# A change to a kernel

A Trainium2 kernel in raw Bass. Each change is traced through the code before it is run; then its result is given, and at the end why.

## The inputs

From the reference program:

~~~python
kernel_name = 'mk_decoder_preln_d1_seqx_r8_1d733e'
~~~

The reference program's inputs, by name, type and shape:

~~~text
x: float32 [32, 128, 128]
ctx_1024: float32 [32, 128, 128]
L0_attn_W_attn: float32 [384, 128]
L0_attn_W_proj: float32 [128, 128]
L0_attn_lora_attn_A: float32 [128, 64]
L0_attn_lora_attn_B: float32 [64, 384]
L0_attn_lora_proj_A: float32 [128, 64]
L0_attn_lora_proj_B: float32 [64, 128]
L0_attn_bn_gamma: float32 [384]
L0_attn_bn_beta: float32 [384]
L0_xattn_Wq: float32 [128, 8]
L0_xattn_bq: float32 [8]
L0_xattn_Wout: float32 [128, 128]
L0_xattn_bout: float32 [128]
L0_ffn_W1: float32 [128, 512]
L0_ffn_b1: float32 [512]
L0_ffn_quantum_phases: float32 [512]
L0_ffn_quantum_weights_real: float32 [512]
L0_ffn_quantum_weights_imag: float32 [512]
L0_ffn_W2: float32 [512, 128]
L0_ffn_b2: float32 [128]
~~~

## The kernel

This version passes the check below.

~~~python
import math
from contextlib import ExitStack
import numpy as np
import concourse.bass as bass
from concourse import mybir
FP32 = mybir.dt.float32
BF16 = mybir.dt.bfloat16
INT32 = mybir.dt.int32
ALU = mybir.AluOpType
ACT = mybir.ActivationFunctionType
AX = mybir.AxisListType
B, T, C = 32, 128, 128
G = 4
NG = B // G
W = G * T
RANK = 64
HD = 8
BH = B * HD
F = 512
FC = F // 128
EPS = 1e-5
K_TOP = int(2 * math.log(256))
TWO_PI = 2.0 * math.pi
PI_A = 6.28125
PI_B = float(np.float32(np.round((TWO_PI - PI_A) * 2**21) / 2**21))
PI_C = TWO_PI - PI_A - PI_B
ROUND = 1.5 * 2.0**23
INSIDE = 1.0 - 1e-6
FLT_MAX = 3.4028234663852886e38
MASKED = -1e30
PADDING, TAKEN = -2e38, -3e38
NV = 18
V_GAMMA, V_BETA, V_THETA, V_REAL, V_IMAG = 0, 3, 6, 10, 14
R_BOUT, R_B2, R_BQ, R_B1 = 0, C, 2 * C, 2 * C + HD
NR = R_B1 + F
LAG = 4
NCH = NG * FC
HB, OB = (1, 2, 3, 6), (5, 7)
POOL_C = 2
NHID = 4
NACT = 6
(T_TURN, T_ANGLE, T_ROUND, T_RED, T_SIN, T_SINH, T_COS, T_MIX, T_KAPPA) = range(9)
def decoder_layer(nc, x, ctx_in, w_attn, w_proj, a_attn, b_attn, a_proj, b_proj, gamma, beta,
                  wq, bq, wout, bout, w1, b1, theta, w_real, w_imag, w2, b2, cos_t, sin_t, out):
    es = ExitStack()
    with es:
        def sb(name, shape, dt=FP32):
            return es.enter_context(nc.sbuf_tensor(name, shape, dt))
        def sem(name):
            return es.enter_context(nc.semaphore(name))
        xs = sb("xs", [T, B, C])
        cs = sb("cs", [T, B, C])
        xn = sb("xn", [T, B, C + 1])
        xnT = sb("xnT", [C, B, T])
        cT = sb("cT", [C, 2, W])
        ident = sb("ident", [128, 128])
        identb = sb("identb", [128, 128], BF16)
        maskb = sb("maskb", [T, T], BF16)
        cosm = sb("cosm", [T, T])
        sinm = sb("sinm", [T, T])
        ones = sb("ones", [128, 128])
        half = sb("half", [128, B])
        vrow = sb("vrow", [NV, 128])
        vcol = sb("vcol", [128, NV])
        rrow = sb("rrow", [1, NR])
        inv128 = sb("inv128", [1, 128])
        negmean = sb("negmean", [128, 128])
        bc = sb("bc", [128, R_B1])
        wa = sb("wa", [128, 3, C])
        lo_a = sb("lo_a", [128, RANK])
        lo_b = sb("lo_b", [RANK, 3 * C])
        lp_a = sb("lp_a", [128, RANK])
        lp_b = sb("lp_b", [RANK, C])
        spread = sb("spread", [RANK, 3, 3 * C])
        lp_aT = sb("lp_aT", [RANK, 128])
        wp = sb("wp", [C, C])
        wmpT = sb("wmpT", [C, C])
        woT = sb("woT", [C, C])
        wm = sb("wm", [128, 3, C])
        wsum = sb("wsum", [128, 3])
        wmT = sb("wmT", [C, 3, C])
        gram = sb("gram", [C, C + 1])
        tg = sb("tg", [C, 3, C])
        q2 = sb("q2", [128, 3])
        mu = sb("mu", [128, 3])
        bn = sb("bn", [128, 6, 3])
        w3 = sb("w3", [128, 3, C])
        mqk = sb("mqk", [C, C])
        wvo = sb("wvo", [C, C])
        st = sb("st", [T, B, 6])
        mv = sb("mv", [T, B, 2])
        ve = sb("ve", [T, B])
        rstd = sb("rstd", [T, B])
        mr = sb("mr", [T, B])
        shift = sb("shift", [T, B])
        gT = sb("gT", [C, 2, W])
        p = sb("p", [T, 2, G, T])
        negmax = sb("negmax", [T, B])
        rowsum = sb("rowsum", [T, B])
        rinv = sb("rinv", [T, B])
        pT = sb("pT", [T, 2, W])
        yT = sb("yT", [C, 2, W])
        ln = sb("ln", [T, 2, G, C])
        lnT = sb("lnT", [C, 2, W])
        wqs = sb("wqs", [C, HD])
        wouts = sb("wouts", [T, C])
        kv = sb("kv", [T, BH])
        q = sb("q", [T, BH])
        kh = sb("kh", [T, 2, BH])
        kx = sb("kx", [T, 2, BH])
        junk = sb("junk", [128, 512])
        junk2 = sb("junk2", [128, 512])
        pw = sb("pw", [T, 2])
        pwb = sb("pwb", [T, 2, T])
        cw = sb("cw", [T, T + 8])
        cw2 = sb("cw2", [T, T + 8])
        cw3 = sb("cw3", [T, T + 8])
        top = sb("top", [T, 16])
        nmx = sb("nmx", [T, 1])
        ex = sb("ex", [T, T])
        sel = sb("sel", [T, T])
        ew = sb("ew", [T, T])
        wsm = sb("wsm", [T, 6])
        wf = sb("wf", [T, 2, C])
        ab = sb("ab", [T, 4, C])
        z = sb("z", [T, C])
        w1s = sb("w1s", [C, F])
        w1p = sb("w1p", [C, F])
        w2s = sb("w2s", [128, FC, C])
        th = sb("th", [128, 9, FC])
        turn = sb("turn", [128, 2, W], INT32)
        ang = sb("ang", [128, 2, W])
        sn = sb("sn", [128, 2, W])
        hid = sb("hid", [128, NHID, W])
        act_f = sb("act_f", [128, NACT, W])
        outs = sb("outs", [T, 2, G, C])
        bank = [es.enter_context(nc.psum_tensor(f"bank{i}", [128, 512], FP32)) for i in range(8)]
        x_in = [sem(f"x_in{g}") for g in range(NG)]
        c_in = [sem(f"c_in{g}") for g in range(NG)]
        attn_w_in, vec_in, proj_w_in, cross_w_in, rows_in, dft_in, w1_in, w2_in = (
            sem(n) for n in ("attn_w_in", "vec_in", "proj_w_in", "cross_w_in", "rows_in", "dft_in", "w1_in", "w2_in"))
        out_sent = [sem("out_sent0"), sem("out_sent1")]
        (consts_set, small_tposed, vec_tposed, lora_spread, vec_copied, lora_prod, wm_ready, wm_tposed, wmT_copied,
         wmpT_done, wmpT_copied, woT_done, woT_copied, bias_spread, bias_copied, gram_done, gram_copied,
         tg_done, bn_var, bn_rstd, w3_ready, mqk_done, mqk_copied, wf_done, wf_copied, kv_ready, kspec_done,
         kspec_copied, w1_mean, w1_ready, theta_ready, sines_done, kappa_ready, q_ready, qspec_done,
         power_ready, corr_done, corr_copied, top_ready, lag_exp, zspec_ready, z_done, z_copied) = (
            sem(n) for n in (
                "consts_set", "small_tposed", "vec_tposed", "lora_spread", "vec_copied", "lora_prod", "wm_ready", "wm_tposed",
                "wmT_copied", "wmpT_done", "wmpT_copied", "woT_done", "woT_copied", "bias_spread", "bias_copied",
                "gram_done", "gram_copied", "tg_done", "bn_var", "bn_rstd", "w3_ready", "mqk_done", "mqk_copied",
                "wf_done", "wf_copied", "kv_ready", "kspec_done", "kspec_copied", "w1_mean", "w1_ready",
                "theta_ready", "sines_done", "kappa_ready", "q_ready", "qspec_done", "power_ready", "corr_done",
                "corr_copied", "top_ready", "lag_exp", "zspec_ready", "z_done", "z_copied"))
        pool_seq = sem("pool_seq")
        dve_seq = sem("dve_seq")
        stats = sem("stats")
        scaled = sem("scaled")
        normed = sem("normed")
        normed_a = sem("normed_a")
        tposed = sem("tposed")
        tcopied = sem("tcopied")
        resid = sem("resid")
        biased = sem("biased")
        (ct_done, ct_copied, k_done, g_done, g_copied, s_done, max_done, pt_done, pt_copied, yt_done, yt_copied,
         y_done, q_done, r_done, o_done) = (
            sem(n) for n in ("ct_done", "ct_copied", "k_done", "g_done", "g_copied", "s_done", "max_done",
                             "pt_done", "pt_copied", "yt_done", "yt_copied", "y_done", "q_done", "r_done", "o_done"))
        v_repeated = sem("v_repeated")
        exp_done = sem("exp_done")
        h_done, turn_done, ang_done, sin_done, hid_done, down_done = (
            sem(n) for n in ("h_done", "turn_done", "ang_done", "sin_done", "hid_done", "down_done"))
        relu_a_done, relu_p_done = sem("relu_a_done"), sem("relu_p_done")
        block = es.enter_context(nc.Block())
        def grp(t, g):
            return t[:, g * G:(g + 1) * G, :]
        def flat(ap):
            return ap.rearrange("p a b -> p (a b)")
        def wait_relu(eng, k):
            if k % FC == POOL_C:
                eng.wait_ge(relu_p_done, k // FC + 1)
            else:
                eng.wait_ge(relu_a_done, k // FC * (FC - 1) + k % FC + (k % FC < POOL_C))
        @block.sync
        def _(sp):
            for g in range(NG):
                sp.dma_start(grp(xs, g), x[g * G:(g + 1) * G].rearrange("b t c -> t b c")).then_inc(x_in[g], 16)
            for g in range(NG):
                sp.dma_start(grp(cs, g), ctx_in[g * G:(g + 1) * G].rearrange("b t c -> t b c")).then_inc(c_in[g], 16)
            sp.dma_start(w1s[:, :], w1).then_inc(w1_in, 16)
            sp.dma_start(rrow[0:1, R_B1:NR], b1.unsqueeze(0)).then_inc(w1_in, 16)
            sp.dma_start(w2s[:, :, :], w2.rearrange("(f p) d -> p f d", p=128)).then_inc(w2_in, 16)
            for g in range(NG):
                sp.wait_ge(o_done, g + 1)
                sp.dma_start(out[g * G:(g + 1) * G].rearrange("b t c -> t b c"),
                             outs[:, g % 2, :, :]).then_inc(out_sent[g % 2], 16)
            sp.wait_ge(out_sent[0], 16 * (NG // 2))
            sp.wait_ge(out_sent[1], 16 * (NG // 2))
        @block.gpsimd
        def _(pool):
            seq = [0]
            def after(ins):
                seq[0] += 1
                ins.then_inc(pool_seq, 1)
                pool.wait_ge(pool_seq, seq[0])
            pool.memset(ident[:, :], 0.0).then_inc(pool_seq, 1)
            pool.memset(maskb[:, :], 0.0).then_inc(pool_seq, 1)
            seq[0] += 2
            pool.wait_ge(pool_seq, seq[0])
            after(pool.affine_select(out=ident[:, :], in_=ident[:, :], compare_op=ALU.not_equal, fill=1.0,
                                     base=0, pattern=[[-1, 128]], channel_multiplier=1))
            pool.affine_select(out=maskb[:, :], in_=maskb[:, :], compare_op=ALU.is_ge, fill=MASKED,
                               base=0, pattern=[[-1, 128]], channel_multiplier=1).then_inc(consts_set, 1)
            pool.tensor_copy(identb[:, :], ident[:, :]).then_inc(consts_set, 1)
            pool.memset(ones[:, :], 1.0).then_inc(consts_set, 1)
            pool.memset(inv128[:, :], 1.0 / 128).then_inc(consts_set, 1)
            pool.memset(negmean[:, :], -1.0 / 128).then_inc(consts_set, 1)
            pool.memset(xn[:, :, C:C + 1], 1.0).then_inc(consts_set, 1)
            after(pool.memset(half[:, :], -0.5))
            for at, n, src in ((V_GAMMA, 3, gamma), (V_BETA, 3, beta), (V_THETA, FC, theta),
                               (V_REAL, FC, w_real), (V_IMAG, FC, w_imag)):
                pool.dma_start(vrow[at:at + n, :], src.rearrange("(n p) -> n p", p=128)).then_inc(vec_in, 16)
            for at, n, src in ((R_BOUT, C, bout), (R_B2, C, b2), (R_BQ, HD, bq)):
                pool.dma_start(rrow[0:1, at:at + n], src.unsqueeze(0)).then_inc(rows_in, 16)
            def scale_group(n, g, add):
                a, b = g * G, (g + 1) * G
                pool.wait_ge(stats, n * NG + g + 1)
                after(pool.tensor_scalar(ve[:, a:b], mv[:, a:b, 1], EPS, 1.0, ALU.add, ALU.mult))
                after(pool.tensor_tensor(rstd[:, a:b], ve[:, a:b], half[:, a:b], ALU.pow))
                after(pool.tensor_tensor(mr[:, a:b], mv[:, a:b, 0], rstd[:, a:b], ALU.mult))
                return pool.tensor_scalar(shift[:, a:b], mr[:, a:b], -1.0, add, ALU.mult, ALU.add)
            def norm_group(n, g, add):
                after(scale_group(n, g, add))
                if g >= 2 or n == 2:
                    pool.wait_ge(tposed, n * NG + g - 1)
                for j in range(G):
                    b = g * G + j
                    ins = pool.tensor_scalar(ln[:, g % 2, j, :], xs[:, b, :], rstd[:, b:b + 1], shift[:, b:b + 1],
                                             ALU.mult, ALU.add)
                ins.then_inc(normed, 1)
            def add_bias(n, g, at):
                pool.wait_ge(normed, n * NG + g + 1)
                row = bc[:, at:at + C].unsqueeze(1).broadcast_to([128, G, C])
                pool.tensor_tensor(grp(xs, g), grp(xs, g), row, ALU.add).then_inc(biased, 1)
            for g in range(NG):
                scale_group(0, g, 1.0).then_inc(scaled, 1)
            pool.wait_ge(bn_var, 1)
            pool.tensor_tensor(bn[:, 1, :], bn[:, 0, :], half[:, 0:3], ALU.pow).then_inc(bn_rstd, 1)
            pool.wait_ge(bias_copied, 1)
            for g in range(NG):
                norm_group(1, g, 0.0)
                add_bias(1, g, R_BOUT)
            def relu(k):
                pool.wait_ge(hid_done, k + 1)
                if k >= NACT:
                    pool.wait_ge(down_done, k - NACT + 1)
                pool.tensor_scalar(act_f[:, k % NACT, :], hid[:, k % NHID, :], FLT_MAX, 0.0, ALU.min,
                                   ALU.max).then_inc(relu_p_done, 1)
            for g in (0, 1):
                norm_group(2, g, 1.0)
                add_bias(2, g, R_B2)
            for k in range(NCH):
                g, c = divmod(k, FC)
                if c == POOL_C:
                    relu(k)
                if c == 1 and g + 2 < NG:
                    norm_group(2, g + 2, 1.0)
                if c == 2 and g + 2 < NG:
                    add_bias(2, g + 2, R_B2)
        @block.scalar
        def _(act):
            def load(sem_, dst, src):
                act.dma_start(dst, src).then_inc(sem_, 16)
            load(attn_w_in, lo_a[:, :], a_attn)
            load(attn_w_in, lp_a[:, :], a_proj)
            load(attn_w_in, lo_b[:, :], b_attn)
            load(attn_w_in, wa[:, :, :], w_attn.rearrange("(n p) c -> p n c", p=128))
            load(proj_w_in, wp[:, :], w_proj)
            load(proj_w_in, lp_b[:, :], b_proj)
            load(cross_w_in, wqs[:, :], wq)
            load(dft_in, cosm[:, :], cos_t)
            load(dft_in, sinm[:, :], sin_t)
            load(dft_in, wouts[:, :], wout)
            def copy(dst, src, scale=1.0):
                return act.activation(dst, src, ACT.Copy, scale=scale)
            def copy_xT(g):
                act.wait_ge(tposed, g + 1)
                copy(flat(grp(xnT, g)), bank[1 + g % 2][:, :]).then_inc(tcopied, 1)
            def copy_cT(g):
                act.wait_ge(ct_done, g + 1)
                if g >= 2:
                    act.wait_ge(k_done, g - 1)
                copy(cT[:, g % 2, :], bank[3 + g % 2][:, :]).then_inc(ct_copied, 1)
            def norm0(g):
                act.wait_ge(scaled, g + 1)
                for j in range(G // 2):
                    b = g * G + j
                    ins = act.activation(xn[:, b, 0:C], xs[:, b, :], ACT.Identity, scale=rstd[:, b:b + 1],
                                         bias=shift[:, b:b + 1])
                ins.then_inc(normed_a, 1)
            norm0(0)
            for g in range(NG):
                if g + 1 < NG:
                    norm0(g + 1)
                copy_xT(g)
                if g == 1:
                    act.wait_ge(wmpT_done, 1)
                    copy(wmpT[:, :], bank[3][:, 0:C]).then_inc(wmpT_copied, 1)
                if g == 4:
                    act.wait_ge(wm_tposed, 1)
                    copy(flat(wmT[:, :, :]), bank[7][:, 0:3 * C]).then_inc(wmT_copied, 1)
                if g == 5:
                    act.wait_ge(woT_done, 1)
                    copy(woT[:, :], bank[3][:, C:2 * C]).then_inc(woT_copied, 1)
                if g == 6:
                    act.wait_ge(bias_spread, 1)
                    copy(bc[:, :], bank[7][:, 0:R_B1]).then_inc(bias_copied, 1)
            act.wait_ge(gram_done, 1)
            copy(gram[:, :], bank[0][:, 0:C + 1], scale=1.0 / (B * T)).then_inc(gram_copied, 1)
            for g in range(4):
                copy_cT(g)
            act.wait_ge(theta_ready, 1)
            act.activation(th[:, T_SIN, :], th[:, T_ANGLE, :], ACT.Sin)
            act.activation(th[:, T_SINH, :], th[:, T_ANGLE, :], ACT.Sin, scale=0.5).then_inc(sines_done, 1)
            act.wait_ge(wf_done, 1)
            copy(flat(wf[:, :, :]), bank[7][:, 0:2 * C]).then_inc(wf_copied, 1)
            act.wait_ge(mqk_done, 1)
            copy(mqk[:, :], bank[6][:, 0:C], scale=float(C) ** -0.5)
            copy(wvo[:, :], bank[6][:, C:2 * C]).then_inc(mqk_copied, 1)
            for g in range(4, NG):
                copy_cT(g)
            def copy_g(g):
                act.wait_ge(g_done, g + 1)
                if g >= 2:
                    act.wait_ge(s_done, g - 1)
                copy(gT[:, g % 2, :], bank[1][:, :]).then_inc(g_copied, 1)
            def copy_pT(g):
                act.wait_ge(pt_done, g + 1)
                if g >= 2:
                    act.wait_ge(yt_done, g - 1)
                copy(pT[:, g % 2, :], bank[4][:, :]).then_inc(pt_copied, 1)
            def exps(g, js):
                act.wait_ge(max_done, g + 1)
                if g >= 2:
                    act.wait_ge(pt_done, g - 1)
                for j in js:
                    b = g * G + j
                    act.activation(p[:, g % 2, j, :], bank[2 + g % 2][:, j * T:(j + 1) * T], ACT.Exp,
                                   bias=negmax[:, b:b + 1], accum_out=rowsum[:, b:b + 1]).then_inc(exp_done, 1)
            def copy_lnT(n, g):
                act.wait_ge(tposed, n * NG + g + 1)
                if n == 1 and g >= 2:
                    act.wait_ge(q_done, g - 1)
                if n == 2:
                    act.wait_ge(q_done, NG) if g < 2 else act.wait_ge(h_done, (g - 1) * FC)
                copy(lnT[:, g % 2, :], bank[0][:, :]).then_inc(tcopied, 1)
            copy_g(0)
            for k in range(NG + 3):
                if 1 <= k <= NG:
                    copy_pT(k - 1)
                if k < NG:
                    exps(k, (0, 1))
                if k + 1 < NG:
                    copy_g(k + 1)
                if k < NG:
                    exps(k, (2, 3))
                if 3 <= k:
                    copy_lnT(1, k - 3)
            act.wait_ge(top_ready, 1)
            act.activation(ex[:, :], cw[:, 0:T], ACT.Exp, bias=nmx[:, 0:1]).then_inc(lag_exp, 1)
            act.wait_ge(z_done, 1)
            copy(z[:, :], bank[3][:, 0:C]).then_inc(z_copied, 1)
            def turns(k):
                act.wait_ge(h_done, k + 1)
                if k >= 2:
                    act.wait_ge(ang_done, k - 1)
                act.activation(turn[:, k % 2, :], bank[HB[k % 4]][:, :], ACT.Identity, scale=0.1 / TWO_PI,
                               bias=th[:, T_TURN, k % FC:k % FC + 1]).then_inc(turn_done, 1)
            def sine(k):
                act.wait_ge(ang_done, k + 1)
                if k >= 2:
                    act.wait_ge(hid_done, k - 1)
                act.activation(sn[:, k % 2, :], ang[:, k % 2, :], ACT.Sin, scale=TWO_PI * INSIDE,
                               bias=th[:, T_ANGLE, k % FC:k % FC + 1]).then_inc(sin_done, 1)
            def relu(k):
                act.wait_ge(hid_done, k + 1)
                if k >= NACT:
                    act.wait_ge(down_done, k - NACT + 1)
                act.activation(act_f[:, k % NACT, :], hid[:, k % NHID, :], ACT.Relu).then_inc(relu_a_done, 1)
            copy_lnT(2, 0)
            for k in range(NCH + 2):
                if k < NCH:
                    turns(k)
                if 1 <= k <= NCH:
                    sine(k - 1)
                if k >= 2 and (k - 2) % FC != POOL_C:
                    relu(k - 2)
                if k % FC == 2 and k // FC + 1 < NG:
                    copy_lnT(2, k // FC + 1)
        @block.vector
        def _(dve):
            seq = [0]
            def after(ins):
                seq[0] += 1
                ins.then_inc(dve_seq, 1)
                dve.wait_ge(dve_seq, seq[0])
            def copy(dst, src):
                return dve.tensor_copy(dst, src)
            def group_stats(g):
                for j in range(G):
                    ins = dve.bn_stats(st[:, g * G + j, :], xs[:, g * G + j, :])
                after(ins)
                for j in range(G):
                    ins = dve.bn_aggr(mv[:, g * G + j, :], st[:, g * G + j, :])
                ins.then_inc(stats, 1)
            def norm0(g):
                dve.wait_ge(scaled, g + 1)
                for j in range(G // 2, G):
                    b = g * G + j
                    ins = dve.tensor_scalar(xn[:, b, 0:C], xs[:, b, :], rstd[:, b:b + 1], shift[:, b:b + 1],
                                            ALU.mult, ALU.add)
                ins.then_inc(normed, 1)
            def spread_lora():
                dve.wait_ge(small_tposed, 1)
                for j in range(3):
                    copy(spread[:, j, :].rearrange("r (i k) -> r i k", k=3)[:, :, j], bank[6][0:RANK, 0:128])
                copy(lp_aT[:, :], bank[6][0:RANK, 128:256]).then_inc(lora_spread, 1)
            def copy_vectors():
                dve.wait_ge(vec_tposed, 1)
                copy(vcol[:, :], bank[6][:, 256:256 + NV]).then_inc(vec_copied, 1)
            def centre_weights():
                dve.wait_ge(lora_prod, 1)
                after(dve.tensor_tensor(flat(wm[:, :, :]), bank[7][:, 0:3 * C], flat(wa[:, :, :]), ALU.add))
                after(dve.reduce_sum(wsum[:, :], wm[:, :, :], AX.X))
                after(dve.tensor_scalar(wsum[:, :], wsum[:, :], 1.0 / C, None, ALU.mult))
                for n in range(3):
                    ins = dve.tensor_scalar(wm[:, n, :], wm[:, n, :], wsum[:, n:n + 1], None, ALU.subtract)
                ins.then_inc(wm_ready, 1)
            def col(i):
                return th[:, i, :]
            def reduce_theta():
                theta_c = vcol[:, V_THETA:V_THETA + FC]
                dve.wait_ge(vec_copied, 1)
                after(dve.tensor_scalar(col(T_ROUND), theta_c, 1.0 / TWO_PI, ROUND, ALU.mult, ALU.add))
                after(dve.tensor_scalar(col(T_ROUND), col(T_ROUND), ROUND, None, ALU.subtract))
                after(dve.scalar_tensor_tensor(col(T_RED), col(T_ROUND), -PI_A, theta_c, ALU.mult, ALU.add))
                after(dve.scalar_tensor_tensor(col(T_RED), col(T_ROUND), -PI_B, col(T_RED), ALU.mult, ALU.add))
                after(dve.scalar_tensor_tensor(col(T_RED), col(T_ROUND), -PI_C, col(T_RED), ALU.mult, ALU.add))
                dve.tensor_scalar(col(T_TURN), col(T_RED), 1.0 / TWO_PI, None, ALU.mult)
                dve.tensor_scalar(col(T_ANGLE), col(T_RED), INSIDE, None, ALU.mult).then_inc(theta_ready, 1)
            def make_kappa():
                wr, wi = vcol[:, V_REAL:V_REAL + FC], vcol[:, V_IMAG:V_IMAG + FC]
                dve.wait_ge(sines_done, 1)
                after(dve.tensor_tensor(col(T_COS), col(T_SINH), col(T_SINH), ALU.mult))
                after(dve.tensor_scalar(col(T_COS), col(T_COS), -2.0, 1.0, ALU.mult, ALU.add))
                after(dve.tensor_tensor(col(T_COS), col(T_COS), wr, ALU.mult))
                after(dve.tensor_tensor(col(T_MIX), col(T_SIN), wi, ALU.mult))
                after(dve.tensor_tensor(col(T_MIX), col(T_MIX), col(T_COS), ALU.add))
                after(dve.tensor_tensor(col(T_MIX), col(T_MIX), wi, ALU.mult))
                dve.tensor_scalar(col(T_KAPPA), col(T_MIX), 0.1, None, ALU.mult).then_inc(kappa_ready, 1)
            dve.memset(spread[:, :, :], 0.0)
            for g in range(NG):
                dve.wait_ge(x_in[g], 16)
                group_stats(g)
                if g >= 2:
                    norm0(g - 2)
                if g == 3:
                    spread_lora()
                if g == 6:
                    centre_weights()
            norm0(NG - 2)
            norm0(NG - 1)
            copy_vectors()
            reduce_theta()
            dve.wait_ge(tg_done, 1)
            copy(mu[:, :], bank[6][:, 0:3 * (C + 1)].rearrange("p (n c) -> p n c", n=3)[:, :, C])
            for n in range(3):
                ins = dve.tensor_tensor_reduce(out=tg[:, n, :], in0=bank[6][:, n * (C + 1):n * (C + 1) + C],
                                               in1=wm[:, n, :], scale=1.0, scalar=0.0, op0=ALU.mult, op1=ALU.add,
                                               accum_out=q2[:, n:n + 1])
            after(ins)
            after(dve.tensor_tensor(bn[:, 2, :], mu[:, :], mu[:, :], ALU.mult))
            dve.scalar_tensor_tensor(bn[:, 0, :], q2[:, :], EPS, bn[:, 2, :], ALU.add,
                                     ALU.subtract).then_inc(bn_var, 1)
            dve.wait_ge(bn_rstd, 1)
            after(dve.tensor_tensor(bn[:, 3, :], bn[:, 1, :], vcol[:, V_GAMMA:V_GAMMA + 3], ALU.mult))
            after(dve.tensor_tensor(bn[:, 4, :], bn[:, 3, :], mu[:, :], ALU.mult))
            after(dve.tensor_tensor(bn[:, 4, :], vcol[:, V_BETA:V_BETA + 3], bn[:, 4, :], ALU.subtract))
            after(dve.tensor_scalar(bn[:, 4, :], bn[:, 4, :], 1.0 / C, None, ALU.mult))
            for n in range(3):
                ins = dve.tensor_scalar(w3[:, n, :], wm[:, n, :], bn[:, 3, n:n + 1], bn[:, 4, n:n + 1],
                                        ALU.mult, ALU.add)
            ins.then_inc(w3_ready, 1)
            make_kappa()
            bqb = bc[:, R_BQ:R_BQ + HD].unsqueeze(1).broadcast_to([128, B, HD])
            def heads(ap):
                return ap.rearrange("p (b h) -> p b h", h=HD)
            dve.wait_ge(k_done, NG)
            dve.wait_ge(bias_copied, 1)
            dve.tensor_tensor(heads(kv[:, :]), heads(bank[5][:, 0:BH]), bqb, ALU.add).then_inc(kv_ready, 1)
            def row_max(g):
                dve.wait_ge(s_done, g + 1)
                dve.tensor_reduce(negmax[:, g * G:(g + 1) * G],
                                  bank[2 + g % 2][:, :].rearrange("p (b t) -> p b t", b=G),
                                  AX.X, ALU.max, negate=True).then_inc(max_done, 1)
            def add_y(g):
                dve.wait_ge(exp_done, (g + 1) * G)
                after(dve.reciprocal(rinv[:, g * G:(g + 1) * G], rowsum[:, g * G:(g + 1) * G]))
                dve.wait_ge(y_done, g + 1)
                for j in range(G):
                    b = g * G + j
                    ins = dve.scalar_tensor_tensor(xs[:, b, :], bank[7][:, j * C:(j + 1) * C], rinv[:, b:b + 1],
                                                   xs[:, b, :], ALU.mult, ALU.add)
                ins.then_inc(resid, 1)
            def copy_yT(g):
                dve.wait_ge(yt_done, g + 1)
                if g >= 2:
                    dve.wait_ge(y_done, g - 1)
                copy(yT[:, g % 2, :], bank[6][:, :]).then_inc(yt_copied, 1)
            def repeat_v(g):
                dve.tensor_copy(grp(cs, g).rearrange("p b (r h) -> p b r h", h=HD),
                                kv[:, g * G * HD:(g + 1) * G * HD].rearrange("p (b h) -> p b h", h=HD)
                                .unsqueeze(2).broadcast_to([T, G, T // HD, HD])).then_inc(v_repeated, 1)
            dve.wait_ge(kv_ready, 1)
            for k in range(NG + 2):
                if 2 <= k:
                    add_y(k - 2)
                if k < NG:
                    row_max(k)
                    repeat_v(k)
                if 2 <= k:
                    dve.wait_ge(resid, k - 1)
                    group_stats(k - 2)
                if 1 <= k <= NG:
                    copy_yT(k - 1)
                if k == 1:
                    dve.wait_ge(kspec_done, 1)
                    copy(flat(kh[:, :, :]), bank[0][:, :])
                    copy(kx[:, 0, :], bank[0][:, BH:2 * BH])
                    dve.tensor_scalar(kx[:, 1, :], bank[0][:, 0:BH], -1.0, None, ALU.mult).then_inc(kspec_copied, 1)
                if k == 2:
                    dve.wait_ge(w1_mean, 1)
                    dve.tensor_tensor(w1p[:, :], bank[0][:, :], w1s[:, :], ALU.add).then_inc(w1_ready, 1)
            dve.wait_ge(q_done, NG)
            dve.tensor_tensor(heads(q[:, :]), heads(bank[5][:, 0:BH]), bqb, ALU.add).then_inc(q_ready, 1)
            dve.wait_ge(qspec_done, 1)
            dve.tensor_tensor_reduce(out=junk[:, :], in0=bank[1][:, :], in1=flat(kh[:, :, :]), scale=1.0, scalar=0.0,
                                     op0=ALU.mult, op1=ALU.add, accum_out=pw[:, 0:1])
            after(dve.tensor_tensor_reduce(out=junk2[:, :], in0=bank[1][:, :], in1=flat(kx[:, :, :]), scale=1.0,
                                           scalar=0.0, op0=ALU.mult, op1=ALU.add, accum_out=pw[:, 1:2]))
            dve.tensor_scalar(pwb[:, 0, :], ones[:, :], pw[:, 0:1], 1.0 / (T * BH), ALU.mult, ALU.mult)
            dve.tensor_scalar(pwb[:, 1, :], ones[:, :], pw[:, 1:2], -1.0 / (T * BH), ALU.mult,
                              ALU.mult).then_inc(power_ready, 1)
            dve.memset(cw[:, T:T + 8], PADDING)
            dve.wait_ge(corr_done, 1)
            copy(cw[:, 0:T], bank[2][:, 0:T]).then_inc(corr_copied, 1)
            dve.wait_ge(corr_copied, 1)
            after(dve.max(top[:, 0:8], cw[:, :]))
            dve.tensor_scalar(nmx[:, :], top[:, 0:1], -1.0, None, ALU.mult).then_inc(top_ready, 1)
            after(dve.match_replace(cw2[:, :], top[:, 0:8], cw[:, :], TAKEN))
            after(dve.max(top[:, 8:16], cw2[:, :]))
            after(dve.memset(top[:, K_TOP:16], PADDING))
            after(dve.match_replace(cw3[:, :], top[:, 8:16], cw2[:, :], TAKEN))
            after(dve.tensor_scalar(sel[:, :], cw3[:, 0:T], TAKEN, None, ALU.is_equal))
            dve.wait_ge(lag_exp, 1)
            after(dve.tensor_tensor_reduce(out=ew[:, :], in0=ex[:, :], in1=sel[:, :], scale=1.0, scalar=0.0,
                                           op0=ALU.mult, op1=ALU.add, accum_out=wsm[:, 0:1]))
            dve.tensor_tensor_reduce(out=junk[:, 0:T], in0=ew[:, :], in1=cosm[:, :], scale=1.0, scalar=0.0,
                                     op0=ALU.mult, op1=ALU.add, accum_out=wsm[:, 1:2])
            dve.tensor_tensor_reduce(out=junk2[:, 0:T], in0=ew[:, :], in1=sinm[:, :], scale=1.0, scalar=0.0,
                                     op0=ALU.mult, op1=ALU.add, accum_out=wsm[:, 2:3])
            after(dve.reciprocal(wsm[:, 3:4], wsm[:, 0:1]))
            after(dve.tensor_scalar(wsm[:, 4:6], wsm[:, 1:3], wsm[:, 3:4], 1.0 / T, ALU.mult, ALU.mult))
            dve.wait_ge(wf_copied, 1)
            dve.tensor_scalar(ab[:, 0, :], wf[:, 1, :], wsm[:, 5:6], None, ALU.mult)
            after(dve.tensor_scalar(ab[:, 1, :], wf[:, 0, :], wsm[:, 5:6], None, ALU.mult))
            dve.scalar_tensor_tensor(ab[:, 2, :], wf[:, 0, :], wsm[:, 4:5], ab[:, 0, :], ALU.mult, ALU.subtract)
            dve.scalar_tensor_tensor(ab[:, 3, :], wf[:, 1, :], wsm[:, 4:5], ab[:, 1, :], ALU.mult,
                                     ALU.add).then_inc(zspec_ready, 1)
            def add_cross(g):
                dve.wait_ge(r_done, g + 1)
                dve.wait_ge(biased, g + 1)
                dve.tensor_tensor(flat(grp(xs, g)), bank[4][:, :], flat(grp(xs, g)), ALU.add).then_inc(resid, 1)
                dve.wait_ge(resid, NG + g + 1)
                group_stats(g)
            def angle(k):
                dve.wait_ge(turn_done, k + 1)
                if k >= 2:
                    dve.wait_ge(sin_done, k - 1)
                dve.scalar_tensor_tensor(ang[:, k % 2, :], bank[HB[k % 4]][:, :], 0.1 / TWO_PI, turn[:, k % 2, :],
                                         ALU.mult, ALU.subtract).then_inc(ang_done, 1)
            def hidden(k):
                dve.wait_ge(sin_done, k + 1)
                if k >= NHID:
                    wait_relu(dve, k - NHID)
                c = k % FC
                dve.scalar_tensor_tensor(hid[:, k % NHID, :], sn[:, k % 2, :], th[:, T_KAPPA, c:c + 1],
                                         bank[HB[k % 4]][:, :], ALU.mult, ALU.add).then_inc(hid_done, 1)
            def output(g):
                dve.wait_ge(down_done, (g + 1) * FC)
                dve.wait_ge(biased, NG + g + 1)
                if g >= 2:
                    dve.wait_ge(out_sent[g % 2], 16 * (g // 2))
                dve.tensor_tensor(flat(outs[:, g % 2, :, :]), bank[OB[g % 2]][:, :], flat(grp(xs, g)),
                                  ALU.add).then_inc(o_done, 1)
            dve.wait_ge(kappa_ready, 1)
            add_cross(0)
            add_cross(1)
            for k in range(NCH + LAG + 2):
                if k < NCH:
                    angle(k)
                if 1 <= k <= NCH:
                    hidden(k - 1)
                if k % FC == 0 and k // FC + 2 < NG:
                    add_cross(k // FC + 2)
                if k >= LAG + FC and (k - LAG) % FC == 1:
                    output((k - LAG) // FC - 1)
        @block.tensor
        def _(pe):
            def mm(dst, lhsT, rhs, start=True, stop=True, **kw):
                return pe.matmul(dst, lhsT, rhs, start=start, stop=stop, **kw)
            def tr(dst, src, n=128):
                return pe.transpose(dst, src, ident[0:n, 0:n])
            def small_transposes():
                pe.wait_ge(attn_w_in, 64)
                tr(bank[6][0:RANK, 0:128], lo_a[:, :])
                tr(bank[6][0:RANK, 128:256], lp_a[:, :]).then_inc(small_tposed, 1)
            def vec_transposes():
                pe.wait_ge(vec_in, 80)
                pe.wait_ge(lora_spread, 1)
                tr(bank[6][:, 256:256 + NV], vrow[:, :], NV).then_inc(vec_tposed, 1)
            def lora_product():
                pe.wait_ge(lora_spread, 1)
                for n in range(3):
                    for j in range(3):
                        ins = mm(bank[7][:, n * C:(n + 1) * C], spread[:, j, n * 128:(n + 1) * 128],
                                 lo_b[:, j * C:(j + 1) * C], start=j == 0, stop=j == 2)
                ins.then_inc(lora_prod, 1)
                pe.wait_ge(proj_w_in, 32)
                mm(bank[3][:, 0:C], lp_b[:, :], lp_aT[:, :], stop=False)
                mm(bank[3][:, 0:C], wp[:, :], ident[:, :], start=False).then_inc(wmpT_done, 1)
            def wm_transposes():
                pe.wait_ge(wm_ready, 1)
                for n in range(3):
                    ins = tr(bank[7][:, n * C:(n + 1) * C], wm[:, n, :])
                ins.then_inc(wm_tposed, 1)
                pe.wait_ge(wmpT_copied, 1)
                mm(bank[3][:, C:2 * C], wp[:, :], wmpT[:, :]).then_inc(woT_done, 1)
            def spread_biases():
                pe.wait_ge(rows_in, 48)
                pe.wait_ge(wmT_copied, 1)
                mm(bank[7][:, 0:R_B1], ones[0:1, :], rrow[0:1, 0:R_B1]).then_inc(bias_spread, 1)
            def ctx_transpose(g):
                pe.wait_ge(c_in[g], 16)
                if g == 0:
                    pe.wait_ge(woT_copied, 1)
                if g >= 2:
                    pe.wait_ge(ct_copied, g - 1)
                for j in range(G):
                    ins = tr(bank[3 + g % 2][:, j * T:(j + 1) * T], cs[:, g * G + j, :])
                ins.then_inc(ct_done, 1)
            def ctx_k(g):
                if g == 0:
                    pe.wait_ge(cross_w_in, 16)
                pe.wait_ge(ct_copied, g + 1)
                for j in range(G):
                    b = g * G + j
                    ins = mm(bank[5][:, b * HD:(b + 1) * HD], cT[:, g % 2, j * T:(j + 1) * T], wqs[:, :])
                ins.then_inc(k_done, 1)
            pe.wait_ge(consts_set, 6)
            for g in range(NG):
                pe.wait_ge(normed, g + 1)
                pe.wait_ge(normed_a, g + 1)
                if g >= 2:
                    pe.wait_ge(tcopied, g - 1)
                for j in range(G):
                    ins = tr(bank[1 + g % 2][:, j * T:(j + 1) * T], xn[:, g * G + j, 0:C])
                ins.then_inc(tposed, 1)
                for j in range(G):
                    b = g * G + j
                    ins = mm(bank[0][:, 0:C + 1], xn[:, b, 0:C], xn[:, b, :], start=b == 0, stop=b == B - 1)
                if g == NG - 1:
                    ins.then_inc(gram_done, 1)
                if g == 0:
                    small_transposes()
                if g == 1:
                    lora_product()
                if g == 4:
                    wm_transposes()
                if g == 5:
                    spread_biases()
                    vec_transposes()
            ctx_transpose(0)
            ctx_transpose(1)
            ctx_k(0)
            pe.wait_ge(gram_copied, 1)
            pe.wait_ge(vec_copied, 1)
            for n in range(3):
                ins = mm(bank[6][:, n * (C + 1):(n + 1) * (C + 1)], wmT[:, n, :], gram[:, :])
            ins.then_inc(tg_done, 1)
            ctx_transpose(2)
            ctx_k(1)
            ctx_transpose(3)
            ctx_k(2)
            ctx_k(3)
            pe.wait_ge(dft_in, 48)
            pe.wait_ge(bias_copied, 1)
            mm(bank[7][:, 0:C], cosm[:, :], wouts[:, :])
            mm(bank[7][:, C:2 * C], sinm[:, :], wouts[:, :]).then_inc(wf_done, 1)
            pe.wait_ge(w3_ready, 1)
            mm(bank[6][:, 0:C], w3[:, 0, :], w3[:, 1, :])
            pe.wait_ge(woT_copied, 1)
            mm(bank[6][:, C:2 * C], w3[:, 2, :], woT[:, :]).then_inc(mqk_done, 1)
            for g in range(4, NG):
                ctx_transpose(g)
                ctx_k(g)
            def scores_left(g):
                if g == 0:
                    pe.wait_ge(mqk_copied, 1)
                    pe.wait_ge(tcopied, NG)
                else:
                    pe.wait_ge(g_copied, g)
                mm(bank[1][:, :], mqk[:, :], flat(grp(xnT, g))).then_inc(g_done, 1)
            def scores(g):
                pe.wait_ge(g_copied, g + 1)
                if g >= 2:
                    pe.wait_ge(exp_done, (g - 1) * G)
                mm(bank[2 + g % 2][:, :].rearrange("p (b t) -> p b t", b=G), identb[:, :],
                   maskb[:, :].unsqueeze(1).broadcast_to([T, G, T]), stop=False, skip_group_check=True)
                for j in range(G):
                    ins = mm(bank[2 + g % 2][:, j * T:(j + 1) * T], gT[:, g % 2, j * T:(j + 1) * T],
                             xnT[:, g * G + j, :], start=False, stop=j == G - 1, skip_group_check=True)
                ins.then_inc(s_done, 1)
            def p_transpose(g):
                pe.wait_ge(exp_done, (g + 1) * G)
                if g == 0:
                    pe.wait_ge(ct_copied, NG)
                else:
                    pe.wait_ge(pt_copied, g)
                for j in range(G):
                    ins = tr(bank[4][:, j * T:(j + 1) * T], p[:, g % 2, j, :])
                ins.then_inc(pt_done, 1)
            def weigh(g):
                pe.wait_ge(pt_copied, g + 1)
                if g:
                    pe.wait_ge(yt_copied, g)
                for j in range(G):
                    ins = mm(bank[6][:, j * T:(j + 1) * T], xn[:, g * G + j, 0:C], pT[:, g % 2, j * T:(j + 1) * T])
                ins.then_inc(yt_done, 1)
            def project(g):
                pe.wait_ge(yt_copied, g + 1)
                if g == 0:
                    pe.wait_ge(wf_copied, 1)
                else:
                    pe.wait_ge(resid, g)
                for j in range(G):
                    ins = mm(bank[7][:, j * C:(j + 1) * C], yT[:, g % 2, j * T:(j + 1) * T], wvo[:, :])
                ins.then_inc(y_done, 1)
            def ln_transpose(n, g):
                pe.wait_ge(normed, n * NG + g + 1)
                if n == 1 and g == 0:
                    pe.wait_ge(w1_ready, 1)
                else:
                    pe.wait_ge(tcopied, n * NG + g)
                for j in range(G):
                    ins = tr(bank[0][:, j * T:(j + 1) * T], ln[:, g % 2, j, :])
                ins.then_inc(tposed, 1)
            def cross_q(g):
                pe.wait_ge(tcopied, NG + g + 1)
                if g == 0:
                    pe.wait_ge(kv_ready, 1)
                for j in range(G):
                    b = g * G + j
                    ins = mm(bank[5][:, b * HD:(b + 1) * HD], lnT[:, g % 2, j * T:(j + 1) * T], wqs[:, :])
                ins.then_inc(q_done, 1)
            scores_left(0)
            for k in range(NG + 4):
                if k < NG:
                    scores(k)
                if 1 <= k <= NG:
                    p_transpose(k - 1)
                if k + 1 < NG:
                    scores_left(k + 1)
                if k == 0:
                    pe.wait_ge(kv_ready, 1)
                    mm(bank[0][:, 0:BH], cosm[:, :], kv[:, :])
                    mm(bank[0][:, BH:2 * BH], sinm[:, :], kv[:, :]).then_inc(kspec_done, 1)
                if k == 2:
                    pe.wait_ge(w1_in, 32)
                    pe.wait_ge(kspec_copied, 1)
                    mm(bank[0][:, :], negmean[:, :], w1s[:, :], stop=False)
                    mm(bank[0][:, :], inv128[0:1, :], rrow[0:1, R_B1:NR], start=False).then_inc(w1_mean, 1)
                if 1 <= k <= NG:
                    weigh(k - 1)
                if 3 <= k < NG + 3:
                    ln_transpose(1, k - 3)
                if 4 <= k:
                    cross_q(k - 4)
                if 1 <= k <= NG:
                    project(k - 1)
            pe.wait_ge(q_ready, 1)
            mm(bank[1][:, 0:BH], cosm[:, :], q[:, :])
            mm(bank[1][:, BH:2 * BH], sinm[:, :], q[:, :]).then_inc(qspec_done, 1)
            pe.wait_ge(power_ready, 1)
            mm(bank[2][:, 0:T], pwb[:, 0, :], cosm[:, :], stop=False)
            mm(bank[2][:, 0:T], pwb[:, 1, :], sinm[:, :], start=False).then_inc(corr_done, 1)
            pe.wait_ge(zspec_ready, 1)
            mm(bank[3][:, 0:C], cosm[:, :], ab[:, 2, :], stop=False)
            mm(bank[3][:, 0:C], sinm[:, :], ab[:, 3, :], start=False).then_inc(z_done, 1)
            def cross_out(g):
                pe.wait_ge(z_copied, 1)
                pe.wait_ge(v_repeated, g + 1)
                if g:
                    pe.wait_ge(resid, NG + g)
                for j in range(G):
                    ins = mm(bank[4][:, j * C:(j + 1) * C], cs[:, g * G + j, :], z[:, :])
                ins.then_inc(r_done, 1)
            def up(k):
                g, c = divmod(k, FC)
                pe.wait_ge(tcopied, 2 * NG + g + 1)
                if k >= 4:
                    pe.wait_ge(hid_done, k - 3)
                mm(bank[HB[k % 4]][:, :], w1p[:, c * 128:(c + 1) * 128], lnT[:, g % 2, :]).then_inc(h_done, 1)
            def down(k):
                g, c = divmod(k, FC)
                wait_relu(pe, k)
                if k == 0:
                    pe.wait_ge(w2_in, 16)
                if c == 0 and g >= 2:
                    pe.wait_ge(o_done, g - 1)
                for j in range(G):
                    ins = mm(bank[OB[g % 2]][:, j * C:(j + 1) * C], act_f[:, k % NACT, j * T:(j + 1) * T],
                             w2s[:, c, :], start=c == 0 and j == 0, stop=c == FC - 1 and j == G - 1,
                             skip_group_check=True)
                ins.then_inc(down_done, 1)
            cross_out(0)
            cross_out(1)
            ln_transpose(2, 0)
            for k in range(NCH + LAG):
                g, c = divmod(k, FC)
                if k < NCH:
                    up(k)
                if c == 0 and g + 2 < NG:
                    cross_out(g + 2)
                if c == 1 and g + 1 < NG:
                    ln_transpose(2, g + 1)
                if k >= LAG:
                    down(k - LAG)
_INS = ["x", "ctx_1024", "L0_attn_W_attn", "L0_attn_W_proj", "L0_attn_lora_attn_A", "L0_attn_lora_attn_B",
        "L0_attn_lora_proj_A", "L0_attn_lora_proj_B", "L0_attn_bn_gamma", "L0_attn_bn_beta", "L0_xattn_Wq",
        "L0_xattn_bq", "L0_xattn_Wout", "L0_xattn_bout", "L0_ffn_W1", "L0_ffn_b1", "L0_ffn_quantum_phases",
        "L0_ffn_quantum_weights_real", "L0_ffn_quantum_weights_imag", "L0_ffn_W2", "L0_ffn_b2"]
def kernel(**inputs):
    import concourse.bacc as bacc
    from concourse.bass_utils import run_bass_kernel_spmd
    nc = bacc.Bacc("TRN2", target_bir_lowering=False, num_devices=1)
    arrays, args = {}, []
    turns = np.outer(np.arange(T), np.arange(T)) % T * (TWO_PI / T)
    tables = {"dft_cos": np.cos(turns).astype(np.float32), "dft_sin": np.sin(turns).astype(np.float32)}
    for name in [*_INS, *tables]:
        a = np.ascontiguousarray(tables[name] if name in tables else inputs[name])
        arrays[f"in_{name}_dram"] = a
        args.append(nc.dram_tensor(f"in_{name}_dram", a.shape, mybir.dt.from_np(a.dtype), kind="ExternalInput").ap())
    args.append(nc.dram_tensor("out_0_dram", (B, T, C), FP32, kind="ExternalOutput").ap())
    decoder_layer(nc, *args)
    r = run_bass_kernel_spmd(nc, [arrays], core_ids=[0])
    return r.results[0]["out_0_dram"]
~~~

## The check

Each version is built for the chip and then run in the instruction-level simulator with its race detector on. The run must end, and the outputs must be finite and agree with the reference within bounds. A version can fail by a data race, a semaphore race, a deadlock, NaN or inf, wrong values, a read of memory that it has not written, or a refusal by the build. The simulator fills memory that was never written with NaN and refuses most reads of bytes that still belong to an earlier tile.

## Change 1, to the kernel above

~~~diff
--- before.py
+++ after.py
@@ -36,6 +36,8 @@
 LAG = 4
 NCH = NG * FC
 HB, OB = (1, 2, 3, 6), (5, 7)
+SPANS = ((0, 1), (1, 1), (2, 2), (4, 2), (6, 1), (7, 1))
+CG = 5
 POOL_C = 2
 NHID = 4
 NACT = 6
@@ -185,6 +187,11 @@
         def _(sp):
             for g in range(NG):
                 sp.dma_start(grp(xs, g), x[g * G:(g + 1) * G].rearrange("b t c -> t b c")).then_inc(x_in[g], 16)
+            for at, n, src in ((R_BOUT, C, bout), (R_B2, C, b2), (R_BQ, HD, bq)):
+                sp.dma_start(rrow[0:1, at:at + n], src.unsqueeze(0)).then_inc(rows_in, 16)
+            for at, n, src in ((V_GAMMA, 3, gamma), (V_BETA, 3, beta), (V_THETA, FC, theta),
+                               (V_REAL, FC, w_real), (V_IMAG, FC, w_imag)):
+                sp.dma_start(vrow[at:at + n, :], src.rearrange("(n p) -> n p", p=128)).then_inc(vec_in, 16)
             for g in range(NG):
                 sp.dma_start(grp(cs, g), ctx_in[g * G:(g + 1) * G].rearrange("b t c -> t b c")).then_inc(c_in[g], 16)
             sp.dma_start(w1s[:, :], w1).then_inc(w1_in, 16)
@@ -217,14 +224,9 @@
             pool.memset(negmean[:, :], -1.0 / 128).then_inc(consts_set, 1)
             pool.memset(xn[:, :, C:C + 1], 1.0).then_inc(consts_set, 1)
             after(pool.memset(half[:, :], -0.5))
-            for at, n, src in ((V_GAMMA, 3, gamma), (V_BETA, 3, beta), (V_THETA, FC, theta),
-                               (V_REAL, FC, w_real), (V_IMAG, FC, w_imag)):
-                pool.dma_start(vrow[at:at + n, :], src.rearrange("(n p) -> n p", p=128)).then_inc(vec_in, 16)
-            for at, n, src in ((R_BOUT, C, bout), (R_B2, C, b2), (R_BQ, HD, bq)):
-                pool.dma_start(rrow[0:1, at:at + n], src.unsqueeze(0)).then_inc(rows_in, 16)
-            def scale_group(n, g, add):
-                a, b = g * G, (g + 1) * G
-                pool.wait_ge(stats, n * NG + g + 1)
+            def scale_group(n, g, add, groups=1):
+                a, b = g * G, (g + groups) * G
+                pool.wait_ge(stats, n * NG + g + groups)
                 after(pool.tensor_scalar(ve[:, a:b], mv[:, a:b, 1], EPS, 1.0, ALU.add, ALU.mult))
                 after(pool.tensor_tensor(rstd[:, a:b], ve[:, a:b], half[:, a:b], ALU.pow))
                 after(pool.tensor_tensor(mr[:, a:b], mv[:, a:b, 0], rstd[:, a:b], ALU.mult))
@@ -242,13 +244,14 @@
                 pool.wait_ge(normed, n * NG + g + 1)
                 row = bc[:, at:at + C].unsqueeze(1).broadcast_to([128, G, C])
                 pool.tensor_tensor(grp(xs, g), grp(xs, g), row, ALU.add).then_inc(biased, 1)
-            for g in range(NG):
-                scale_group(0, g, 1.0).then_inc(scaled, 1)
+            for g, groups in SPANS:
+                scale_group(0, g, 1.0, groups).then_inc(scaled, groups)
             pool.wait_ge(bn_var, 1)
             pool.tensor_tensor(bn[:, 1, :], bn[:, 0, :], half[:, 0:3], ALU.pow).then_inc(bn_rstd, 1)
             pool.wait_ge(bias_copied, 1)
             for g in range(NG):
                 norm_group(1, g, 0.0)
+            for g in range(NG):
                 add_bias(1, g, R_BOUT)
             def relu(k):
                 pool.wait_ge(hid_done, k + 1)
@@ -306,18 +309,19 @@
                 if g == 1:
                     act.wait_ge(wmpT_done, 1)
                     copy(wmpT[:, :], bank[3][:, 0:C]).then_inc(wmpT_copied, 1)
-                if g == 4:
+                if g == 3:
                     act.wait_ge(wm_tposed, 1)
                     copy(flat(wmT[:, :, :]), bank[7][:, 0:3 * C]).then_inc(wmT_copied, 1)
-                if g == 5:
                     act.wait_ge(woT_done, 1)
                     copy(woT[:, :], bank[3][:, C:2 * C]).then_inc(woT_copied, 1)
-                if g == 6:
+                if g == 4:
                     act.wait_ge(bias_spread, 1)
                     copy(bc[:, :], bank[7][:, 0:R_B1]).then_inc(bias_copied, 1)
+                if g >= CG:
+                    copy_cT(g - CG)
             act.wait_ge(gram_done, 1)
             copy(gram[:, :], bank[0][:, 0:C + 1], scale=1.0 / (B * T)).then_inc(gram_copied, 1)
-            for g in range(4):
+            for g in range(NG - CG, NG):
                 copy_cT(g)
             act.wait_ge(theta_ready, 1)
             act.activation(th[:, T_SIN, :], th[:, T_ANGLE, :], ACT.Sin)
@@ -327,8 +331,6 @@
             act.wait_ge(mqk_done, 1)
             copy(mqk[:, :], bank[6][:, 0:C], scale=float(C) ** -0.5)
             copy(wvo[:, :], bank[6][:, C:2 * C]).then_inc(mqk_copied, 1)
-            for g in range(4, NG):
-                copy_cT(g)
             def copy_g(g):
                 act.wait_ge(g_done, g + 1)
                 if g >= 2:
@@ -464,13 +466,14 @@
                 group_stats(g)
                 if g >= 2:
                     norm0(g - 2)
-                if g == 3:
+                if g == 2:
                     spread_lora()
-                if g == 6:
+                if g == 4:
                     centre_weights()
+                if g == 7:
+                    copy_vectors()
             norm0(NG - 2)
             norm0(NG - 1)
-            copy_vectors()
             reduce_theta()
             dve.wait_ge(tg_done, 1)
             copy(mu[:, :], bank[6][:, 0:3 * (C + 1)].rearrange("p (n c) -> p n c", n=3)[:, :, C])
@@ -683,26 +686,28 @@
                     ins.then_inc(gram_done, 1)
                 if g == 0:
                     small_transposes()
-                if g == 1:
+                if g == 0:
                     lora_product()
+                if g == 3:
+                    wm_transposes()
                 if g == 4:
-                    wm_transposes()
-                if g == 5:
                     spread_biases()
                     vec_transposes()
-            ctx_transpose(0)
-            ctx_transpose(1)
-            ctx_k(0)
+                if g >= CG:
+                    ctx_transpose(g - CG)
+                if g > CG:
+                    ctx_k(g - CG - 1)
+            ctx_transpose(NG - CG)
+            ctx_k(NG - CG - 1)
             pe.wait_ge(gram_copied, 1)
             pe.wait_ge(vec_copied, 1)
             for n in range(3):
                 ins = mm(bank[6][:, n * (C + 1):(n + 1) * (C + 1)], wmT[:, n, :], gram[:, :])
             ins.then_inc(tg_done, 1)
-            ctx_transpose(2)
-            ctx_k(1)
-            ctx_transpose(3)
-            ctx_k(2)
-            ctx_k(3)
+            for g in range(NG - CG + 1, NG):
+                ctx_transpose(g)
+                ctx_k(g - 1)
+            ctx_k(NG - 1)
             pe.wait_ge(dft_in, 48)
             pe.wait_ge(bias_copied, 1)
             mm(bank[7][:, 0:C], cosm[:, :], wouts[:, :])
@@ -711,9 +716,6 @@
             mm(bank[6][:, 0:C], w3[:, 0, :], w3[:, 1, :])
             pe.wait_ge(woT_copied, 1)
             mm(bank[6][:, C:2 * C], w3[:, 2, :], woT[:, :]).then_inc(mqk_done, 1)
-            for g in range(4, NG):
-                ctx_transpose(g)
-                ctx_k(g)
             def scores_left(g):
                 if g == 0:
                     pe.wait_ge(mqk_copied, 1)
~~~

### Trace

1. Hunks in order.
 - Constants: `SPANS`, `CG = 5`.
 - Sync: eight small loads into `rrow` (`rows_in`) and `vrow` (`vec_in`) are now issued here; the same loads leave gpsimd.
 - gpsimd: `scale_group` gains `groups` (columns of `ve`, `rstd`, `mr`, `shift`; `stats`, `scaled`).
 - gpsimd: all eight `norm_group(1, g)` now precede all eight `add_bias(1, g)` (`ln`, `xs`, `normed`, `biased`).
 - scalar: `wmT`, `woT` copies move to g==3, `bc` to g==4; `copy_cT(0..2)` enter the loop, 3..7 follow the gram copy.
 - vector: `spread_lora` at g==2, `centre_weights` at 4, `copy_vectors` at 7.
 - tensor: `lora_product` at g==0, `wm_transposes` at 3, biases and vectors at 4; `ctx_transpose`/`ctx_k` are spread over loop and tail (banks 3, 4, 5).

2. Moved loads. Three loads give `rows_in` 48 and five give `vec_in` 80, matching `pe.wait_ge(rows_in, 48)` and `pe.wait_ge(vec_in, 80)`. Both waits ask for the full total, so no partial count can meet them. The Trainium skill's DMA page says only the full increment means the data has landed; that is what is awaited. `rrow[0:1, R_B1:NR]` is a disjoint range on `w1_in`. The destinations are not written by anyone earlier, and SP waits on nothing before these loads. Dtypes do not change, so a plain load on SP is legal.

3. Spans. (0,1) waits stats 1, scaled becomes 1; (1,1) stats 2, scaled 2; (2,2) columns 8..15, stats 4, scaled 4; (4,2) stats 6, scaled 6; (6,1) and (7,1) give 7 and 8. Coverage is 0..7 once.
 Can vector stall on scaled before supplying the stats? At vector g=4, `norm0(2)` waits scaled 3; `group_stats(0..4)` is issued already, so stats 4 is reached. At g=6, `norm0(4)` waits scaled 5, needing stats 6, with seven groups issued. Both close.
 `then_inc(scaled, 2)` increments by two. The Trainium skill's overview speaks of compute semaphores incrementing by 1, without showing a refusal of another amount. A wait of 3 is simply met at 4. This stays a small doubt about the build.
 `rstd` completes through `after`, and `scaled` sits on the `shift` write, so readers see both.

4. Pool reorder. `norm_group(1, g)` for g=2 waits `tposed` 9, for g=7 waits 14; PE's `ln_transpose(1, g-2)` supplies these from `normed` without any `biased`. Is `xs` read by a normalisation after the bias is added? No: every group-g read is issued earlier, and `pool.wait_ge(normed, n * NG + g + 1)` guards the write, which also orders the Q7 cores. Vector's `group_stats(g)` reading `xs` completes before the stats value that group's normalisation awaits. `add_cross(g)` waits `biased` g+1, and Pool issues all eight before `norm_group(2, 0)`. No cycle.

5. LoRA early. PE g=0 needs normed 1 and normed_a 1. Vector's `norm0(0)` stands before `spread_lora` in g=2, so normed 1 precedes the wait on `small_tposed`. PE `small_transposes` waits attn_w_in 64 and writes bank 6; vector copies and raises `lora_spread`; PE then multiplies into bank 7 and bank 3.
 Is PE's block at g=0 circular? Vector g=2 needs only scaled 1 and x data, so no. The memset of `spread` precedes the copies: `after` on later bn_stats has already waited past it on the in-order Vector queue.

6. Centring and transposes. Vector g=4 waits `lora_prod`, supplied by PE g=0. PE g=3 needs normed 4, which vector gives at g=5, after `centre_weights`; normed_a 4 comes from scalar g=2, and tcopied 2 from scalar g=1. PE then has `wm_ready`, writes bank 7 after vector's bank 7 read, and waits `wmpT_copied` from scalar g=1. Scalar g=1 first does `norm0(2)`, needing scaled 3, hence stats 4 from vector g=3, which does not depend on scalar. Closed.
 Scalar g=3 does `norm0(4)` (stats 6, vector g=5), copies xT(3), then waits `wm_tposed` and `woT_done`, both at the end of PE g=3.

7. Biases. PE g=4 needs normed 5 (vector g=6), normed_a 5 (scalar g=3), tcopied 3. `spread_biases` waits `wmT_copied` before overwriting bank 7. Scalar g=4 reads bank 7 on `bias_spread`; the next bank 7 write waits `bias_copied`. `vec_transposes` writes bank 6 columns 256..273 after `lora_spread`. Vector g=7 waits `vec_tposed`; PE g=4 needs nothing later than vector g=6. The next bank 6 write, tg, waits `vec_copied`.

8. Context schedule on PE: g=5 ct0; g=6 ct1, k0; g=7 ct2, k1; then ct3, k2; tg; ct4, k3, ct5, k4, ct6, k5, ct7, k6; k7. Each appears once.
 Scalar: g=5 copy 0, g=6 copy 1, g=7 copy 2, gram copy, then 3..7.
 - ct0 into bank 3 waits `woT_copied`, from scalar g=3. The earlier wmpT read was closed by `wmpT_copied`.
 - k0 waits ct_copied 1 (scalar g=5).
 - copy 2 overwrites cT slot 0 after `k_done` 1, from PE g=6.
 - ct2 waits ct_copied 1; k1 waits 2; ct3 waits 2; k2 waits 3, from scalar g=7.
 - copy 3 waits ct_done 4 and k_done 2, both before tg.
 - copy 4 waits ct_done 5, after tg; tg waits `gram_copied`, which precedes copy 3. No cycle.
 - copy 7 waits k_done 6 (k5), issued before ct7. k7 waits ct_copied 8.

9. Does context work in the loop damage the open gram group? Gram accumulates in bank 0; context uses banks 3, 4, 5. The Trainium skill's PSUM page limits `first_mm` clearing to the one bank containing the output, so bank 0's bits are untouched. `copy_xT` uses banks 1 and 2.

10. Tail. Scalar now finishes copy 7 before `theta_ready`, sines, `wf_done`, `mqk_done`. Vector's `w3_ready` precedes `make_kappa`, so PE reaches `mqk_done` without `sines_done`. PE has all k's before `wf`; `wf` needs `bias_copied` only. Bank 3's reuse in `scores(1)` follows k6, which waited ct_copied 7; bank 4's reuse waits `ct_copied` NG. Bank 6's reuse for mqk follows `w3_ready`, after vector's tg reads. `kv` reads bank 5 after `k_done` 8, and bank 5 is next written after `kv_ready`.

11. No fault was found. The riskiest new access is ct0's write of bank 3 inside the loop, closed by `pe.wait_ge(woT_copied, 1)`; the riskiest wait is PE's `lora_spread` at g=0, closed by vector g=2 issuing `norm0(0)` first. The remaining doubt is the increment of two. The forecast is a pass.

Verdict before the run: it passes the check (chance of passing: 92 in 100).

### Result

The version passed the check.

## Why change 1 passed

A near version deadlocked:

~~~text
DeadlockException: Deadlock detected!
simulate(): machine quiescent with 37 timeline(s) still parked — deadlock:
  core 0 I-1036: parked on SemWait { wait: SyncWait { sync_type: semaphore, id: 128, ant_name: Some("vec_tposed"), wait_mode: sem_ge_imm, wait_value: Some(1), wait_reg: None }, receive_overhead_ns: 7 }
  core 0 I-149: parked on SemWait { wait: SyncWait { sync_type: semaphore, id: 171, ant_name: Some("stats"), wait_mode: sem_ge_imm, wait_value: Some(7), wait_reg: None }, receive_overhead_ns: 35 }
[cut]
~~~

From that version to this one:

~~~diff
--- before.py
+++ after.py
@@ -471,5 +471,5 @@
                 if g == 4:
                     centre_weights()
-                if g == 5:
+                if g == 7:
                     copy_vectors()
             norm0(NG - 2)
~~~

The easiest break is vector's wait on `vec_tposed`, because PE raises it at the end of g=4. That pass first needs `pe.wait_ge(normed, g + 1)`, value 5. The fifth `normed` comes from `norm0(4)`, which vector issues at g=6 under `norm0(g - 2)`. With `if g == 7:` before `copy_vectors()`, vector has issued `norm0(4)` and `norm0(5)` before it blocks, so PE can go on. The rest of PE's g=4 is also met: `normed_a` 5 and `wmT_copied` come from scalar g=3, `tcopied` 3 from scalar g=2, `lora_spread` from vector g=2, and the row and vector loads come from SP.

The near version had `if g == 5:`. Vector had then issued only `norm0(0)` to `norm0(3)` and six `group_stats`. The message shows a wait on `vec_tposed` for 1, which is vector's line, and one on `stats` for 7, which is Pool's span `(6, 1)`; both fit a vector stopped in g=5. PE's matching stop on `normed` 5 is not in the printed part and is likely. The rule comes from the code: an in-order engine must issue what its producer needs before it waits on that producer. By the same count g=6 would also hold (not run).

The trace in hindsight. The forecast was right. Step 7 decided it: PE g=4 needs `normed` 5 from vector g=6, while vector waits for `vec_tposed` only at g=7. Step 6 is false in "which does not depend on scalar": vector g=3 stands behind `spread_lora`, whose `small_tposed` needs PE g=0 and hence `normed_a` 1 from scalar. That increment comes from the `norm0(0)` before scalar's loop, so no cycle follows. Step 5's "needs only scaled 1 and x data" omits vector g=2's own wait on `small_tposed`, which PE raises before it waits on `lora_spread`, so again no cycle follows. Step 10's "`wf` needs `bias_copied` only" omits `pe.wait_ge(dft_in, 48)`, which is met by loads that scalar issues at its start. The other counts checked hold. The pass settles step 3's doubt for this build and simulator: `then_inc(scaled, groups)` with 2 is accepted. It settles nothing about the chip. Step 11 named another wait as riskiest, though step 7 had closed the one that the near version broke.

To carry over. When a blocking wait is moved inside a loop on an in-order engine, find the producer's loop pass and count the increments that pass needs from the waiting engine before it raises the awaited semaphore; all of these must be issued before the wait.
